# A change to a kernel

A Trainium2 kernel in raw Bass. Each change is traced through the code before it is run; then its result is given, and at the end why.

## The inputs

From the reference program:

~~~python
kernel_name = 'mk_gnn_ffn_d2_gnn_r8_2d706c'
~~~

The reference program's inputs, by name, type and shape:

~~~text
x: float32 [1536, 512]
src: int32 [49152]
dst: int32 [49152]
L0_gnn_img_feats: float32 [64, 36, 1024]
L0_gnn_Wf: float32 [512, 256]
L0_gnn_bf: float32 [256]
L0_gnn_Wi: float32 [1024, 256]
L0_gnn_bi: float32 [256]
L0_gnn_Wa: float32 [256, 1]
L0_gnn_ba: float32 [1]
L0_gnn_Wn: float32 [512, 512]
L0_gnn_bn: float32 [512]
L0_gnn_Wim: float32 [1024, 512]
L0_gnn_bim: float32 [512]
L0_gnn_Wap: float32 [1024, 512]
L0_gnn_bap: float32 [512]
L0_ffn_router_w: float32 [512, 8]
L0_ffn_w1: float32 [8, 512, 256]
L0_ffn_b1: float32 [8, 256]
L0_ffn_w2: float32 [8, 256, 512]
L0_ffn_b2: float32 [8, 512]
L0_ffn_gamma: float32 [8, 512]
L0_ffn_beta: float32 [8, 512]
L1_gnn_w_self: float32 [512, 512]
L1_gnn_w_neigh: float32 [512, 512]
L1_gnn_bias: float32 [512]
L1_gnn_gamma: float32 [512]
L1_gnn_beta: float32 [512]
~~~

## The kernel

This version passes the check below. Parts that the changes do not touch are left out, as marked.

~~~python
from contextlib import ExitStack
import concourse.bass as bass
from concourse import mybir
ALU = mybir.AluOpType
ACT = mybir.ActivationFunctionType
F32 = mybir.dt.float32
F32R = mybir.dt.float32r
BF16 = mybir.dt.bfloat16
I32 = mybir.dt.int32
U32 = mybir.dt.uint32
U16 = mybir.dt.uint16
I16 = mybir.dt.int16
AX_X = mybir.AxisListType.X
P = 128
RSQRT_MAGIC = 1597463007.0
TOPK = 2
EXACT = 4096
GNN_EPS = 1e-5
EXPERT_EPS = 1e-6
def gnn_moe_kernel(nc, x, src, dst, img, wf, bf, wi, bi, wa, ba, wn, bn, wim, bim, wap, bap,
                   router, w1, b1, w2, b2, ffn_gamma, ffn_beta,
                   w_self, w_neigh, l1_bias, l1_gamma, l1_beta, out, xf_dram, y_dram):
    N, D = x.shape
    NB = N // P
    DC = D // P
    NJ = N // 512
    JB = 512 // P
    EC = src.shape[1]
    KI, R = img.shape[1], img.shape[2]
    PJ = wf.shape[1]
    PC = PJ // P
    NE, F = w1.shape[0], w1.shape[2]
    FC = F // P
    NCH = (N * TOPK + NE * (P - 1)) // P
    SW = 32
    CT, CW = 4, 32
    RB = R // 2
    NQ = N // CT
    OWN_BANKS = (4, 5, 6, 7)
    AHEAD = 2
    BETA_BANKS = (5, 6, 1, 2, 7, 3, 6, 7, 6, 7, 6, 7)
    GC = 4
    EG = EC // GC
    WIN = 24
    XS = 4
    XG = NJ
    GB = NB // XG
    GROUPS = ((0, 2), (2, 4), (4, 6), (6, 8), (8, 10), (10, 11), (11, 12))
    ROUTE_BANKS = (4, 4, 4, 4, 4, 2, 3)
    XR, TR = 4, 2
    PAIR = 2
    ALU_GROUPS = ((0, 4), (4, 8), (8, 12))
    HB = 8
    assert 3 * EG == 8 * R and R % 3 == 0 and PC == 2 and NCH <= SW and D == 512 and NJ == 3 and NCH == 31
    with ExitStack() as ctx:
        def sb(name, shape, dt=F32):
            return ctx.enter_context(nc.sbuf_tensor(name, shape, dt))
        def sem(name):
            return ctx.enter_context(nc.semaphore(name))
        ps = ctx.enter_context(nc.psum_tensor("ps", [P, 8, 512], F32))
        AX = 0
        AW = AX + NB * D
        AH = AW + NE * DC * F
        AT = AH + NB * D
        AN = AT + NB * D
        def beneath(name, start, size):
            with ExitStack() as place:
                if start:
                    place.enter_context(nc.sbuf_tensor(name + "_before", [P, start], F32))
                return place.enter_context(nc.sbuf_tensor(name, [P, size], F32R))
# ... lines 71 to 76 left out
        def at(start, size):
            return arena[:, start:start + size]
# ... lines 79 to 107 left out
        work_r = beneath("work_r", 0, 6656)
        work = sb("work", [P, 6656])
# ... lines 110 to 118 left out
        OC = 2 * GC
        WW = NB * WIN
        def pair_rows(start, n, pairs):
            return at(start, n * pairs).bitcast(I16).rearrange("p (a n c) -> p a n c", a=pairs, c=2)
        num_win = pair_rows(AH, WW, 1)
        oh_win = [pair_rows(AH + (k + 1) * WW * OC // 2, WW, GC).bitcast(BF16) for k in range(4)]
        oh_lo = [pair_rows((AW, AH - DC * PJ)[k // 2] + (k % 2) * P * OC // 2, P, GC).bitcast(BF16) for k in range(4)]
        assert P * OC == DC * PJ and 5 * WW * OC // 2 <= NB * D and DC * (2 * PJ + 3 * D) <= NE * DC * F
        RA = R + 1
        att_all = work[:, 0:NB * RA].rearrange("p (b r) -> p b r", b=NB)
        att = att_all[:, :, 0:R]
        wa_col = work[:, 0:4 * CW].rearrange("p (m r) -> p m r", m=PC)
        logits_T = at(AN, 2 * NQ).rearrange("p (h n) -> p h n", h=2)
        att_red = work[:, 448:448 + NB]
        att_inv = work[:, 464:464 + NB]
        attT = work[:, 512:512 + N]
        gate_T = work_r[:, 4096:4096 + N]
        xb = work[:, 1024:2048].rearrange("p (b d) -> p b d", b=2)
        xsT = work[:, 2048:3072].rearrange("p (b c n) -> p b c n", b=2, c=DC)
        hbT = work[:, 3584:3584 + 2 * F].rearrange("p (b c n) -> p b c n", b=2, c=FC)
        yt = work[:, 4096:5120].rearrange("p (b d) -> p b d", b=2)
        yu = work[:, 5120:6144].rearrange("p (b d) -> p b d", b=2)
        l1g_row = work[:, 0:D]
        l1b_row = work[:, D:2 * D]
        cfb = [work_r[:, a:a + NB * P].rearrange("p (b n) -> p b n", b=NB) for a in (3584, 3584 + NB * P)]
        cf = [work_r[:, a:a + NB * P].rearrange("p (b n) -> p b n", b=NB) for a in (5120, 2048)]
        into = at(AN + NB * D - N, N)
        hot = work[:, 1024:1024 + 4 * 48].rearrange("p (b c) -> p b c", b=4)
# ... lines 147 to 150 left out
        is_act = work[:, 1408:1408 + 2 * NB].rearrange("p (b k) -> p b k", b=NB)
        nib_i = work[:, 1440:1440 + NB * 3].bitcast(I32).rearrange("p (b c) -> p b c", b=NB)
        val_i = work[:, 1488:1488 + NB].bitcast(I32)
        shift_i = work[:, 1504:1504 + 2 * NB].bitcast(I32).rearrange("p (b k) -> p b k", b=NB)
        shift_f = work[:, 1536:1536 + 2 * NB].rearrange("p (b k) -> p b k", b=NB)
# ... lines 156 to 186 left out
        img_out = work[:, 4608:4608 + D]
# ... lines 188 to 196 left out
        over_bf = sb("over_bf", [P, 1], BF16)
        over = sb("over", [P, 1], I32)
        deg_inv = base_f[:, 0:NB]
        rw_sb = sb("rw_sb", [P, DC, NE])
        logits = sb("logits", [P, NB, NE])
        top_v = sb("top_v", [P, NB, 8])
        top_i = sb("top_i", [P, NB, 8], U32)
        top_f = sb("top_f", [P, TOPK, NB])
        gate_d = sb("gate_d", [P, NB])
        gate_e = sb("gate_e", [P, NB])
        gates = sb("gates", [P, TOPK, NB])
        sel = sb("sel", [P, TOPK, NB, NE])
        sel_bf = sb("sel_bf", [P, (2 * NB - 1) * NE], BF16)
        gate_w = sb("gate_w", [P, 2, NB, NE])
        gate_r = work_r[:, 4096 + N:4096 + N + NB * 4 * NE].rearrange("p (b k e) -> p b k e", b=NB, k=4)
        b1_col = sb("b1_col", [P, NE * FC])
        beta_sb = sb("beta_sb", [4 * NE, D])
        beta_r = sb("beta_r", [4 * NE, D], F32R)
        odd_part = work[:, 4496:4498]
        odd_i = work[:, 4498:4499].bitcast(I32)
        pos = work[:, 5216:5216 + NB * NE].rearrange("p (b e) -> p b e", b=NB)
        pos_t = work[:, 5120:5120 + NB * NE].rearrange("p (b e) -> p b e", b=NB)
        cnt_i = sb("cnt_i", [P, NE], I32)
        cnt_f = sb("cnt_f", [P, NE])
        end_f = sb("end_f", [P, NE])
        off_f = sb("off_f", [P, NE])
        one_f = sb("one_f", [P, NE])
        slot_f = sb("slot_f", [P, TOPK, NB])
        slot_i = sb("slot_i", [P, TOPK, NB], I32)
        slot_hi = sb("slot_hi", [P, TOPK, NB], I32)
        slot_lo = sb("slot_lo", [P, TOPK, NB], I32)
        lo_oh = work[:, 2560:2560 + NB * P].bitcast(BF16).rearrange("p (k b n) -> p k b n", k=TOPK, b=NB)
        hi_oh = work[:, 4096:4096 + NB * 2 * SW].bitcast(BF16).rearrange("p (k b n) -> p k b n", k=TOPK, b=NB)
# ... lines 230 to 245 left out
        gnnw_in = sem("gnnw_in")
        x_again = [sem(f"x_again{g}") for g in range(XG)]
        w1_in = sem("w1_in")
        w2_in = sem("w2_in")
        b1_in = sem("b1_in")
        b2_in = sem("b2_in")
        gamma_in = sem("gamma_in")
        l1w_in = sem("l1w_in")
        xf_out = [sem(f"xf_out{i}") for i in range(XR)]
        img_out_zero = sem("img_out_zero")
        img_out_ps = sem("img_out_ps")
        img_out_ready = sem("img_out_ready")
        g0_ps = sem("g0_ps")
        logits_read = sem("logits_read")
        consts_ready = sem("consts_ready")
        pool_order = sem("pool_order")
        dve_order = sem("dve_order")
        edge_oh = sem("edge_oh")
        edge_oh_used = sem("edge_oh_used")
        pass_out = sem("pass_out")
        src_k_ready = sem("src_k_ready")
        edges_f = sem("edges_f")
        base_ps = sem("base_ps")
        outside_ready = sem("outside_ready")
        outside_ps = sem("outside_ps")
# ... lines 271 to 275 left out
        counts_zero = sem("counts_zero")
        counts_ready = sem("counts_ready")
        scales_ready = sem("scales_ready")
        var_ready = sem("var_ready")
# ... lines 280 to 282 left out
        tr_sb = sem("tr_sb")
# ... lines 284 to 352 left out
        TR_X, TR_ATT = 0, NB
        TR_XF = TR_ATT + NJ
        TR_GATE = TR_XF + NB
# ... lines 356 to 361 left out
        def _(sp):
# ... lines 363 to 378 left out
            sp.wait_ge(img_out_zero, 1)
            sp.dma_start(img_out[R:RA, :], bap.rearrange("(o d) -> o d", o=1)).then_inc(gnnw_in, 16)
            sp.dma_start(rw_sb[:], router.rearrange("(k p) n -> p k n", p=P)).then_inc(gnnw_in, 16)
            sp.dma_start(b1_col[:], b1).then_inc(b1_in, 16)
# ... lines 383 to 389 left out
            for g in range(XG):
                sp.dma_start(x_sb[:, g * GB:(g + 1) * GB, :], xb_dram[:, g * GB:(g + 1) * GB, :]).then_inc(
                    x_again[g], 16)
            sp.wait_ge(h1_ps, DC * NJ)
            sp.dma_start(w1v[:, NE - 1:NE], w1d[:, NE - 1:NE]).then_inc(w1_in, 16)
            sp.wait_ge(out_ps, NB)
# ... lines 396 to 403 left out
            def store(j, b):
                sp.wait_ge(yg_ready, j + 1)
                sp.dma_start(y_dram[bass.ds(j * P, P), :], yu[:, b, :]).then_inc(y_out[b], 16)
# ... lines 407 to 428 left out
        def _(pool):
            pool.memset(counts[:].rearrange("p b n -> p (b n)").bitcast(F32), 0.0).then_inc(counts_zero, 1)
            pool.memset(img_out[0:RA, :], 0.0).then_inc(img_out_zero, 1)
            pool.memset(ident[:], 0.0).then_inc(pool_order, 1)
            pool.memset(before_bf[:], 0.0).then_inc(pool_order, 1)
            pool.memset(row0, 0.0).then_inc(pool_order, 1)
            pool.wait_ge(pool_order, 3)
            pool.memset(row0[0:1, :], 1.0).then_inc(consts_ready, 1)
            pool.affine_select(out=ident[:], in_=ident[:], compare_op=ALU.not_equal, fill=1.0, base=0,
                               pattern=[[-1, P]], channel_multiplier=1).then_inc(consts_ready, 1)
            pool.affine_select(out=before_bf[:], in_=before_bf[:], compare_op=ALU.is_ge, fill=1.0, base=0,
                               pattern=[[-1, P]], channel_multiplier=1).then_inc(consts_ready, 1)
            pool.memset(ones_bf[:], 1.0).then_inc(consts_ready, 1)
            pool.memset(count_max[:], 0.0).then_inc(consts_ready, 1)
            pool.iota(iota_n, pattern=[[1, N]], base=0, channel_multiplier=0).then_inc(consts_ready, 1)
            pool.iota(iota_i[:], pattern=[[1, P]], base=0, channel_multiplier=0).then_inc(consts_ready, 1)
            pool.iota(key_i, pattern=[[0, 3], [1, 16]], base=-32, channel_multiplier=0).then_inc(consts_ready, 1)
            pool.iota(iota_pi[:], pattern=[[1, 1]], base=0, channel_multiplier=1).then_inc(consts_ready, 1)
            def gather(j):
                if j == 0:
                    pool.wait_ge(tok_ready, 2)
                    for i in range(XR):
                        pool.wait_ge(xf_out[i], 16 * NB // XR)
                if j >= XS:
                    pool.wait_ge(xs_ps, j - XS + 1)
                    pool.wait_ge(xb_ready, j - XS + 1)
                pool.indirect_dma_start(out=xs[j % XS], out_offset=None, in_=xf_dram,
                                        in_offset=bass.IndirectOffsetOnAxis(tok[:, j:j + 1], 0)
                                        ).then_inc(xs_in[j % XS], 16)
            def scale(j):
                e = pool.value_load(chunk_e[0:1, j:j + 1], min_val=0, max_val=NE - 1)
                if j == 0:
                    pool.wait_ge(gamma_in, 16)
                pool.wait_ge(yu_ready, j + 1)
                pool.tensor_tensor(yu[:, j % 2, :], yu[:, j % 2, :], gamma_row[:, bass.ds(e * D, D)],
                                   ALU.mult).then_inc(yg_ready, 1)
# ... lines 465 to 490 left out
        def _(pe):
            mm = nc.tensor.matmul
            def turn(t, pieces):
                if t >= 2:
                    pe.wait_ge(tr_sb, t - 1)
                for to, fr in pieces:
                    last = nc.tensor.transpose(to, fr, ident[0:fr.shape[0], 0:fr.shape[0]])
                last.then_inc(tr_ps, 1)
            def turn_rows(t0, rows, n0, b0, b1):
                for b in range(b0, b1):
                    pe.wait_ge(xn_ready, n0 + b + 1)
                    bank = ps[:, 6 + (t0 + b) % 2, :]
                    turn(t0 + b, [(bank[:, c * P:(c + 1) * P], rows[:, b, c * P:(c + 1) * P]) for c in range(DC)])
            pe.wait_ge(consts_ready, 9)
            for j in range(NJ):
                turn_rows(TR_X, xn, 0, j * JB, (j + 1) * JB)
                if j == NJ - 1:
                    pe.wait_ge(edges_f, 1)
                    pe.wait_ge(tr_sb, TR_X + NB)
                    mm(ps[:, 7, 0:EG], row0, dst_f[:, 0:EC:GC], start=True, stop=True).then_inc(base_ps, 1)
                    pe.wait_ge(img_in, 64)
                    for m in range(PC):
# ... lines 513 to 516 left out
                pe.wait_ge(attw_in, 48)
                pe.wait_ge(tr_sb, TR_X + (j + 1) * JB)
                for m in range(PC):
                    t = j * PC + m
# ... lines 521 to 532 left out
            pe.wait_ge(outside_ready, 1)
            mm(ps[:, 7, EG:EG + 1], ones_bf[:], outside_bf[:], start=True, stop=True).then_inc(outside_ps, 1)
            pe.wait_ge(loose_ready, 1)
            pe.wait_ge(proj_sb, PC * NJ)
            pe.wait_ge(wa_spread, 1)
            def logits_part(r, m):
                pe.wait_ge(tanh_sb, PC * r + m + 1)
                h, k = r // RB, r % RB
                for t in range(CT):
                    last = mm(ps[t * CW:(t + 1) * CW, h, 0:NQ], wa_col[:, m, CW - 1 - k:2 * CW - 1 - k],
                              tanh_t[r % 3][:, m, t * NQ:(t + 1) * NQ], start=(k == 0 and m == 0),
                              stop=(k == RB - 1 and m == PC - 1))
                last.then_inc(att_ps, 1)
            def window_chunk(g, pair, q):
                if q % OC == 0:
                    pe.wait_ge(win_oh, pair + 1)
                if q % GC == 0:
                    pe.wait_ge(win_bank_free, g + 1)
                a, c = q % OC // 2, q % 2
                last = mm(ps[:, 2 + (q // GC) % 4, 0:WW], oh_lo[pair % 4][:, a, :, c],
                          oh_win[pair % 4][:, a, :, c], start=(q % GC == 0), stop=(q % GC == GC - 1))
                if q % GC == GC - 1:
                    last.then_inc(win_ps, 1)
# ... lines 556 to 561 left out
            def count_chunk(k, c, b, start, stop):
                pe.wait_ge(edge_oh, k * EC + c + 1)
                for s in range(2):
                    for j in range(NJ):
                        last = mm(ps[:, 2 + s * NJ + j, :], oh_src[:, b, s * P:(s + 1) * P],
                                  oh_dst[:, b, j * 512:(j + 1) * 512], start=start, stop=stop)
                last.then_inc(edge_oh_used, 1)
# ... lines 569 to 589 left out
            for k in range(DC):
                last = mm(ps[0:RA, 6, :], ctx_T[:, k, :], wap_sb[:, k, :], start=(k == 0), stop=(k == DC - 1))
            last.then_inc(img_out_ps, 1)
            pe.wait_ge(win_bank_free, EG + 4)
            for t in range(DC * NJ):
                j, m = t // DC, t % DC
                if t >= 4:
                    pe.wait_ge(h1_sb, t - 3)
                for k in range(DC):
                    last = mm(ps[:, 2 + t % 4, :], wn_sb[:, k, m * P:(m + 1) * P], xT[:, k, j * 512:(j + 1) * 512],
                              start=(k == 0), stop=(k == DC - 1))
                last.then_inc(h1_ps, 1)
            pe.wait_ge(over_flag, 1)
            mm(ps[:, 1, 0:1], ones_bf[:], over_bf[:], start=True, stop=True)
            for d in range(NB):
                last = mm(ps[:, 1, 16 + d:17 + d], into[:, d * P:(d + 1) * P], one_f[:, 0:1], start=True, stop=True)
            last.then_inc(over_ps, 1)
            pe.wait_ge(att_ready, 1)
            pe.wait_ge(img_out_ready, 1)
            for j in range(NJ):
                bank = ps[0:RA, 6 + (TR_ATT + j) % 2, :]
                turn(TR_ATT + j, [(bank[:, i * P:(i + 1) * P], att_all[:, j * JB + i, :]) for i in range(JB)])
            for b in range(NB):
                pe.wait_ge(h1_sb, DC * (b // JB + 1))
                if b < 4:
                    pe.wait_ge(h1_sb, DC * (NJ - 1) + b + 1)
                else:
                    pe.wait_ge(lo_ready, b - 3)
                for k in range(DC):
                    last = mm(ps[:, 2 + b % 4, :], hT[:, k, b * P:(b + 1) * P], wap_sb[:, k, :], start=(k == 0),
                              stop=(k == DC - 1))
                last.then_inc(g0_ps, 1)
            pe.wait_ge(over_ready, 1)
            n_over = pe.value_load(over[0:1, 0:1], min_val=0, max_val=P)
            def message(d):
                bank = ps[:, d % 4, :]
                if d >= 4:
                    pe.wait_ge(out_read, d - 3)
                mm(bank, attT[0:RA, d * P:(d + 1) * P], img_out[0:RA, :], start=True, stop=False)
                for k in range(DC):
                    mm(bank, hT[:, k, d * P:(d + 1) * P], wap_sb[:, DC + k, :], start=False, stop=False)
                pe.wait_ge(cf_ready, d + 1)
                for b in range(NB):
                    if b == NB - 1:
                        with pe.If(n_over > 0):
                            pe.wait_ge(lo_ready, NB)
                            pe.wait_ge(rest_ready, d + 1)
                            for r in range(NB):
                                for rows in (rows_hi, rows_lo[0]):
                                    last = mm(bank, cf_rest0[:, r, :], rows[:, r, :], start=False, stop=False)
                            last.then_inc(rest_used, 1)
                    if d == 0:
                        pe.wait_ge(lo_ready, b + 1)
                    mm(bank, cf[d % 2][:, b, :], rows_hi[:, b, :], start=False, stop=False)
                    last = mm(bank, cf[d % 2][:, b, :], rows_lo[0][:, b, :], start=False, stop=(b == NB - 1))
                last.then_inc(out_ps, 1)
            def turn_group(g0, g1):
                for b in range(g0, g1):
                    pe.wait_ge(xn_ready, NB + b + 1)
                    bank = ps[:, 6 + (TR_XF + b) % 2, :]
                    turn(TR_XF + b, [(bank[:, c * P:(c + 1) * P], xn2[:, b % XR, c * P:(c + 1) * P]) for c in range(DC)])
            def route_group(g0, g1):
                g = [a for a, _ in GROUPS].index(g0)
                if ROUTE_BANKS[g] < 4:
                    pe.wait_ge(out_read, g1)
                elif g > 0:
                    pe.wait_ge(logits_read, g)
                for b in range(g0, g1):
                    pe.wait_ge(tr_sb, TR_XF + b + 1)
                    for k in range(DC):
                        last = mm(ps[:, ROUTE_BANKS[g], b * NE:(b + 1) * NE], xT2[:, b % TR, k, :], rw_sb[:, k, :],
                                  start=(k == 0), stop=(k == DC - 1))
                last.then_inc(router_ps, 1)
            pe.wait_ge(tr_sb, TR_ATT + NJ)
            for d in range(NB):
                message(d)
                if d >= 2 and d % 2 == 0:
                    turn_group(d - 2, d)
                if d >= 3 and d % 2 == 1:
                    route_group(d - 3, d - 1)
            for b in (NB - 2, NB - 1):
                turn_group(b, b + 1)
                route_group(b, b + 1)
            pe.wait_ge(sel_ready, 1)
            for s in range(NB):
                mm(ps[:, 1, 0:NB * NE], before_bf[:] if s == 0 else ones_bf[:],
                   sel_bf[:, (NB - 1 - s) * NE:(2 * NB - 1 - s) * NE], start=(s == 0), stop=(s == NB - 1))
# ... lines 677 to 688 left out
            for j in range(NJ):
                bank = ps[0:4 * NE, 6 + (TR_GATE + j) % 2, :]
                turn(TR_GATE + j, [(bank[:, i * P:(i + 1) * P], gate_r[:, j * JB + i].rearrange(
                    "p k e -> p (k e)").bitcast(F32)) for i in range(JB)])
            pe.wait_ge(tr_sb, TR_GATE + NJ)
            def gate_beta(b0, b1):
                for b in range(b0, b1):
                    if BETA_BANKS[b] in BETA_BANKS[:b]:
                        pe.wait_ge(beta_read, b - BETA_BANKS[:b][::-1].index(BETA_BANKS[b]))
                    mm(ps[:, BETA_BANKS[b], :], gate_T[0:4 * NE, b * P:(b + 1) * P], beta_r[:],
                       start=True, stop=True).then_inc(beta_ps, 1)
            pe.wait_ge(tok_ready, 2)
            gate_beta(0, 6)
            pe.wait_ge(w2_in, 16)
            def turn_tokens(j, u, turns, free):
                b = u % 2
                pe.wait_ge(xs_in[u % XS], 16 * (turns + 1))
                if free is not None:
                    pe.wait_ge(xs_T, free)
                for c in range(DC):
                    last = nc.tensor.transpose(ps[:, 4 + b, c * P:(c + 1) * P], xs[u % XS][:, c * P:(c + 1) * P], ident[:])
                last.then_inc(xs_ps, 1)
            def expert_of(j):
                return pe.value_load(chunk_e[0:1, bass.ds(j, 1)], min_val=0, max_val=NE - 1)
            def hidden(j, b, free):
                pe.wait_ge(w1_taken, j + 1)
                pe.wait_ge(xs_T, j + 1)
                if free is not None:
                    pe.wait_ge(hidT_sb, free)
                for c in range(FC):
                    for k in range(DC):
                        last = mm(ps[:, b, c * P:(c + 1) * P], w1_now[b][:, k * F + c * P:k * F + (c + 1) * P],
                                  xsT[:, b, k, :], start=(k == 0), stop=(k == DC - 1))
                last.then_inc(hid_ps, 1)
            def expert_out(j, b, free):
                e = expert_of(j)
                pe.wait_ge(hidT_sb, j + 1)
                if free is not None:
                    pe.wait_ge(yt_ready, free)
                for k in range(FC):
                    last = mm(ps[:, 2 + b, :], hbT[:, b, k, :], w2_sb[:, bass.ds(e * (FC * D) + k * D, D)],
                              start=(k == 0), stop=(k == FC - 1))
                last.then_inc(y_ps, 1)
            def expert_step(n, u, turns, more=True):
                hidden(n + u, u % 2, n + (u - 1))
                if more:
                    turn_tokens(n + (u + 1), u + 1, turns, n + u)
                expert_out(n + (u - 1), 1 - u % 2, n + (u - 2) if u > 1 else None)
# ... lines 737 to 754 left out
            def neigh(b):
                pe.wait_ge(tr_sb, TR_X3 + b + 1)
                if b >= 4:
                    pe.wait_ge(lo_ready, NB + b - 3)
                for k in range(DC):
                    last = mm(ps[:, b % 4, :], xT[:, k, b * P:(b + 1) * P], wg_sb[:, k, :], start=(k == 0),
                              stop=(k == DC - 1))
                last.then_inc(g_ps, 1)
            def turn_block(b):
                pe.wait_ge(xn_ready, 2 * NB + b + 1)
                bank = ps[:, 6 + (TR_X3 + b) % 2, :]
                turn(TR_X3 + b, [(bank[:, c * P:(c + 1) * P], xn3[:, b % 4, c * P:(c + 1) * P]) for c in range(DC)])
            def own(b):
                if b >= 4:
                    pe.wait_ge(l1_read, b - 3)
                for k in range(DC):
                    last = mm(ps[:, OWN_BANKS[b % 4], :], xT[:, k, b * P:(b + 1) * P], ws_sb[:, k, :], start=(k == 0),
                              stop=(k == DC - 1))
                last.then_inc(own_ps, 1)
# ... lines 774 to 795 left out
            pe.wait_ge(l1w_in, 64)
            pe.wait_ge(tr_sb, TR_X3 + NB)
            for b in range(AHEAD):
                own(b)
# ... lines 800 to 805 left out
        def _(act):
            def evac(to, fr):
                return nc.scalar.activation(to, fr, ACT.Copy)
            def apply_norm(to, fr, b):
                return nc.scalar.activation(to[:, b, :], fr[:, b, :], ACT.Identity, bias=shift[:, b:b + 1],
                                            scale=rstd[:, b:b + 1])
            def turned_out(t0, b, to):
                act.wait_ge(tr_ps, t0 + b + 1)
                evac(to, ps[:, 6 + (t0 + b) % 2, :].rearrange("p (c n) -> p c n", c=DC)).then_inc(tr_sb, 1)
            def roots(n, g0, g1):
                act.wait_ge(var_ready, n + 1)
                nc.scalar.activation(nt_a[:, g0:g1], var_e[:, g0:g1], ACT.Sqrt).then_inc(root_ready, 1)
            def norm_span(j):
                roots(j, j * JB, (j + 1) * JB)
                act.wait_ge(scales_ready, j + 1)
                for b in range(j * JB, (j + 1) * JB):
                    apply_norm(xn, x_sb, b).then_inc(xn_ready, 1)
# ... lines 823 to 832 left out
            act.wait_ge(img_bias_ready, 1)
            act.wait_ge(proj_sb, PC * NJ)
            def tanh_region(r, u, before):
                for m in range(PC):
                    if before is not None:
                        act.wait_ge(att_ps, PC * 3 * before + (PC * u + m + 1))
                    nc.scalar.activation(tanh_t[u][:, m, :], node_proj[:, m, :], ACT.Tanh,
                                         bias=img_bias[:, m, bass.ds(r, 1)]).then_inc(tanh_sb, 1)
# ... lines 841 to 851 left out
            def h1_tile(t):
                j, m = t // DC, t % DC
                act.wait_ge(h1_ps, t + 1)
                nc.scalar.activation(hT[:, m, j * 512:(j + 1) * 512], ps[:, 2 + t % 4, :], ACT.Identity,
                                     bias=bn_sb[:, m:m + 1]).then_inc(h1_sb, 1)
# ... lines 857 to 860 left out
            nc.scalar.activation(att, att, ACT.Exp).then_inc(att_exp, 1)
            for t in range(DC, DC * NJ):
                h1_tile(t)
            def count_tile(d):
                if d >= 2:
                    act.wait_ge(out_ps, d - 1)
                evac(cf[d % 2], counts[:, :, d * P:(d + 1) * P]).then_inc(cf_ready, 1)
            act.wait_ge(counts_ready, 1)
            act.wait_ge(img_out_ps, 1)
            count_tile(0)
            count_tile(1)
            for j in range(NJ):
                t = TR_ATT + j
                act.wait_ge(tr_ps, t + 1)
                evac(attT[0:RA, j * 512:(j + 1) * 512], ps[0:RA, 6 + t % 2, :]).then_inc(tr_sb, 1)
            for b in range(NB):
                act.wait_ge(g0_ps, b + 1)
                evac(rows_hi[:, b, :], ps[:, 2 + b % 4, :]).then_inc(hi_ready, 1)
            def norm_group(g0, g1):
                act.wait_ge(scales_ready, XG + [a for a, _ in GROUPS].index(g0) + 1)
                for b in range(g0, g1):
                    if b >= XR:
                        act.wait_ge(tr_ps, TR_XF + b - XR + 1)
                        act.wait_ge(xf_out[b % XR], 16 * (b // XR))
                    nc.scalar.activation(xn2[:, b % XR, :], x_sb[:, b, :], ACT.Identity, bias=shift[:, b:b + 1],
                                         scale=rstd[:, b:b + 1]).then_inc(xn_ready, 1)
                for b in range(g0, g1):
                    act.wait_ge(xn_ready, NB + b + 1)
                    act.dma_start(xf_blocks[:, b, :], xn2[:, b % XR, :]).then_inc(xf_out[b % XR], 16)
            def turned_group(g0, g1):
                for b in range(g0, g1):
                    if b >= TR:
                        g = [a for a, _ in GROUPS].index((b - TR) // 2 * 2 if b - TR < NB - 2 else b - TR)
                        act.wait_ge(router_ps, g + 1)
                    turned_out(TR_XF, b, xT2[:, b % TR])
# ... lines 896 to 907 left out
            def tokens_out(j, b, free):
                act.wait_ge(xs_ps, j + 1)
                if free is not None:
                    act.wait_ge(hid_ps, free)
                evac(xsT[:, b], ps[:, 4 + b, :].rearrange("p (c n) -> p c n", c=DC)).then_inc(xs_T, 1)
            def hidden_out(j, b, free):
                e = act.value_load(chunk_e[0:1, bass.ds(j, 1)], min_val=0, max_val=NE - 1)
                act.wait_ge(hid_ps, j + 1)
                if free is not None:
                    act.wait_ge(y_ps, free)
                for c in range(FC):
                    last = nc.scalar.activation(hbT[:, b, c, :], ps[:, b, c * P:(c + 1) * P], ACT.Relu,
                                                bias=b1_col[:, bass.ds(e * FC + c, 1)])
                last.then_inc(hidT_sb, 1)
            def root(j, b):
                act.wait_ge(yv_ready, j + 1)
                nc.scalar.activation(e_mv[:, b, 3:4], e_mv[:, b, 2:3], ACT.Sqrt).then_inc(sd_ready, 1)
            def take_w1(j, b, free):
                e = act.value_load(chunk_e[0:1, bass.ds(j, 1)], min_val=0, max_val=NE - 1)
                if free is not None:
                    act.wait_ge(hid_ps, free)
                evac(w1_now[b], w1_sb[:, bass.ds(e * (DC * F), DC * F)]).then_inc(w1_taken, 1)
            def step(n, u, more=2):
                hidden_out(n + u, u % 2, n + (u - 1))
                if more > 0:
                    tokens_out(n + (u + 1), 1 - u % 2, n + u)
                if more > 1:
                    take_w1(n + (u + 2), u % 2, n + (u + 1))
                root(n + (u - 1), 1 - u % 2)
# ... lines 937 to 941 left out
            for j in range(NJ):
                t = TR_GATE + j
                act.wait_ge(tr_ps, t + 1)
                evac(gate_T[0:4 * NE, j * 512:(j + 1) * 512], ps[0:4 * NE, 6 + t % 2, :]).then_inc(tr_sb, 1)
            tokens_out(0, 0, None)
            act.wait_ge(b1_in, 16)
# ... lines 948 to 962 left out
            def norm_pair(g):
                roots(XG + g, PAIR * g, PAIR * (g + 1))
                act.wait_ge(scales_ready, n0 + g + 1)
                for b in range(PAIR * g, PAIR * (g + 1)):
                    if b >= 4:
                        act.wait_ge(tr_ps, TR_X3 + b - 3)
                    nc.scalar.activation(xn3[:, b % 4, :], x_sb[:, b, :], ACT.Identity, bias=shift[:, b:b + 1],
                                         scale=rstd[:, b:b + 1]).then_inc(xn_ready, 1)
            def high_part(b):
                act.wait_ge(g_ps, b + 1)
                evac(rows_hi[:, b, :], ps[:, b % 4, :]).then_inc(hi_ready, 1)
            def count_block(d):
                if d >= 2:
                    act.wait_ge(l1_ps, d - 1)
                evac(cfb[d % 2], counts[:, :, d * P:(d + 1) * P]).then_inc(cfb_ready, 1)
# ... lines 978 to 1003 left out
        def _(dve):
            order = [0]
            v = nc.vector
            def link(ins):
                order[0] += 1
                ins.then_inc(dve_order, 1)
                dve.wait_ge(dve_order, order[0])
            def newton(to, var, tmp):
                link(v.tensor_tensor(tmp, to, to, ALU.mult))
                link(v.scalar_tensor_tensor(out=tmp, in0=tmp, scalar=-0.5, in1=var, op0=ALU.mult, op1=ALU.mult))
                link(v.scalar_tensor_tensor(out=to, in0=tmp, scalar=1.5, in1=to, op0=ALU.add, op1=ALU.mult))
            def rsqrt(to, var, tmp):
                link(v.tensor_scalar(tmp.bitcast(I32), var.bitcast(I32), 1, None, ALU.logical_shift_right))
                link(v.tensor_scalar(to.bitcast(I32), tmp.bitcast(I32), -1.0, RSQRT_MAGIC, ALU.mult, ALU.add))
                for _ in range(3):
                    newton(to, var, tmp)
            roots = [0]
            def row_scales(g0, g1, act_root=False):
                for b in range(g0, g1):
                    last = v.bn_aggr(mv[:, b, :], stats[:, b, :])
# ... lines 1024 to 1034 left out
                v.scalar_tensor_tensor(out=shift[:, g0:g1], in0=mv[:, g0:g1, 0], scalar=-1.0, in1=rstd[:, g0:g1],
                                       op0=ALU.mult, op1=ALU.mult).then_inc(scales_ready, 1)
            def row_norms(g0, g1, act_root=False):
                for b in range(g0, g1):
                    last = v.bn_stats(stats[:, b, :], x_sb[:, b, :])
                link(last)
                row_scales(g0, g1, act_root)
# ... lines 1042 to 1070 left out
            def window_rows(pair, k):
                for to, n, of in ((oh_lo[k], P, lo_16), (oh_win[k], WW, win_16)):
                    pairs = of[:, bass.ds(OC * pair, OC)].rearrange("p (a c) -> p a c", c=2)
                    last = v.tensor_tensor(to, num_win[:, :, 0:n, :].to_broadcast([P, GC, n, 2]),
                                           pairs.unsqueeze(2).to_broadcast([P, GC, n, 2]), ALU.is_equal)
                last.then_inc(win_oh, 1)
            def window_add(g, u):
                base = dve.value_load(base_i[0:1, bass.ds(g, 1)], min_val=0, max_val=N - WIN)
                dve.wait_ge(win_ps, g + 1)
                dve.wait_ge(win_bank_free, g + 4)
                at_base = counts[:, :, bass.ds(base, WIN)]
                v.tensor_tensor(at_base, at_base, ps[:, 2 + u % 4, 0:WW].rearrange("p (b w) -> p b w", w=WIN),
                                ALU.add).then_inc(win_bank_free, 1)
# ... lines 1084 to 1096 left out
            dve.wait_ge(counts_zero, 1)
            dve.wait_ge(proj_sb, PC * NJ)
            v.memset(nt_b[:, 0:1], 0.0).then_inc(win_bank_free, 4)
            dve.wait_ge(num_ready, 1)
            window_rows(0, 0)
            window_rows(1, 1)
            def window_turn(i, more=True):
                for u in range(8):
                    if u % 2 == 0 and (more or u < 4):
                        window_rows(4 * i + (u // 2 + 2), (u // 2 + 2) % 4)
                    window_add(8 * i + u, u)
# ... lines 1108 to 1111 left out
            def edge_rows(k, c, b):
                v.tensor_scalar(oh_src[:, b, :], iota_n[:, 0:2 * P], src_k[:, bass.ds(c, 1)], None, ALU.is_equal)
                v.tensor_scalar(oh_dst[:, b, :], iota_n, dst_f[:, bass.ds(c, 1)], None,
                                ALU.is_equal).then_inc(edge_oh, 1)
            n_loose = dve.value_load(loose[0:1, 0:1], min_val=0, max_val=P)
            with dve.If(n_loose > 0):
# ... lines 1118 to 1133 left out
                dve.wait_ge(pass_out, NB // 2)
            v.memset(nt_b[:, 0:1], 0.0).then_inc(counts_ready, 1)
            dve.wait_ge(gnnw_in, 96)
            v.tensor_copy(ctx_T[:, :, R], bim_sb[:]).then_inc(img_ctx_ready, 1)
            dve.wait_ge(attw_in, 48)
            dve.wait_ge(logits_turned, 1)
            v.memset(att_all[:, :, R:RA], 1.0)
            att_of = att.rearrange("p (t c) r -> p t c r", t=CT)
            for h in range(2):
                rows = ps[:, h, 0:NQ].rearrange("p (c t r) -> p t c r", c=NQ // P, t=CT)
                last = v.tensor_scalar(att_of[:, :, :, h * RB:(h + 1) * RB], rows[:, :, :, 0:RB], ba_sb[:, 0:1], None,
                                       ALU.add)
            link(last)
            link(v.tensor_reduce(att_red, att, AX_X, ALU.max))
            v.tensor_tensor(att, att, att_red.unsqueeze(2).to_broadcast([P, NB, R]),
                            ALU.subtract).then_inc(att_shift, 1)
            dve.wait_ge(img_out_ps, 1)
            v.tensor_tensor(img_out[0:RA, :], img_out[0:RA, :], ps[0:RA, 6, :], ALU.add).then_inc(img_out_ready, 1)
            dve.wait_ge(counts_ready, 1)
            link(v.tensor_reduce(into, counts[:].rearrange("p b n -> p n b"), AX_X, ALU.add))
            link(v.tensor_reduce(count_max[:], into, AX_X, ALU.max))
            v.tensor_scalar(over_bf[:], count_max[:], float(EXACT), None, ALU.is_gt).then_inc(over_flag, 1)
            dve.wait_ge(att_exp, 1)
            link(v.tensor_reduce(att_red, att, AX_X, ALU.add))
            link(v.reciprocal(att_inv, att_red))
            v.tensor_tensor(att, att, att_inv.unsqueeze(2).to_broadcast([P, NB, R]),
                            ALU.mult).then_inc(att_ready, 1)
            dve.wait_ge(over_ps, 1)
            v.tensor_copy(over[:], ps[:, 1, 0:1]).then_inc(over_ready, 1)
            link(v.tensor_scalar(deg_inv, ps[:, 1, 16:16 + NB], 1.0, None, ALU.max))
            v.reciprocal(deg_inv, deg_inv)
            def rest_tile(d):
                with dve.If(n_over > 0):
                    dve.wait_ge(cf_ready, d + 1)
                    if d >= 1:
                        dve.wait_ge(rest_used, d)
                    v.tensor_tensor(cf_rest0, counts[:, :, d * P:(d + 1) * P], cf[d % 2].bitcast(F32),
                                    ALU.subtract).then_inc(rest_ready, 1)
            for b in range(NB):
                dve.wait_ge(hi_ready, b + 1)
                v.tensor_tensor(rows_lo[0][:, b, :], ps[:, 2 + b % 4, :], rows_hi[:, b, :].bitcast(F32),
                                ALU.subtract).then_inc(lo_ready, 1)
            dve.wait_ge(over_ready, 1)
            n_over = dve.value_load(over[0:1, 0:1], min_val=0, max_val=P)
            rest_tile(0)
            dve.wait_ge(beta_in, 64)
            v.tensor_scalar(odd_i, iota_pi[:], NE.bit_length() - 1, 1, ALU.logical_shift_right, ALU.bitwise_and)
            link(v.tensor_copy(beta_r[:], beta_sb[:]))
            v.tensor_copy(odd_part[:, 0:1], odd_i)
            link(v.tensor_tensor(beta_sb[:], beta_sb[:], beta_r[:].bitcast(F32), ALU.subtract))
            v.tensor_scalar(odd_part[:, 1:2], odd_part[:, 0:1], -1.0, 1.0, ALU.mult, ALU.add)
            link(v.tensor_scalar(beta_sb[:], beta_sb[:], odd_part[0:4 * NE, 0:1], None, ALU.mult))
            v.scalar_tensor_tensor(out=beta_r[:], in0=beta_r[:].bitcast(F32), scalar=odd_part[0:4 * NE, 1:2],
                                   in1=beta_sb[:], op0=ALU.mult, op1=ALU.add).then_inc(beta_ready, 1)
            v.tensor_copy(iota_b, iota_f[:])
# ... lines 1189 to 1280 left out
            def shifted(b0, b1):
                for b in range(b0, b1):
                    dve.wait_ge(beta_ps, b + 1)
                    v.tensor_tensor(x_sb[:, b, :], x_sb[:, b, :], ps[:, BETA_BANKS[b], :],
                                    ALU.add).then_inc(beta_read, 1)
            shifted(0, 6)
            def residual(j, b):
                dve.wait_ge(y_ps, j + 1)
                dve.wait_ge(xb_ready, j + 1)
                v.tensor_tensor(yt[:, b, :], ps[:, 2 + b, :], xb[:, b, :], ALU.add).then_inc(yt_ready, 1)
                dve.wait_ge(yt_ready, j + 1)
                v.bn_stats(e_stats[:, b, :], yt[:, b, :]).then_inc(es_ready, 1)
                dve.wait_ge(es_ready, j + 1)
                v.memset(nt_b[:, 0:1], 0.0)
                v.bn_aggr(e_mv[:, b, 0:2], e_stats[:, b, :]).then_inc(em_ready, 1)
                dve.wait_ge(em_ready, j + 1)
                v.tensor_scalar(e_mv[:, b, 2:3], e_mv[:, b, 1:2], EXPERT_EPS, None, ALU.add).then_inc(yv_ready, 1)
            def scaled(j, b, half):
# ... lines 1299 to 1310 left out
                v.tensor_scalar(yu[:, b, :], yt[:, b, :], e_mv[:, b, 0:1], e_mv[:, b, 7:8],
                                ALU.subtract, ALU.mult).then_inc(yu_ready, 1)
            shifted(6, NB)
            residual(0, 0)
# ... lines 1315 to 1328 left out
            def low_part(b):
                dve.wait_ge(hi_ready, NB + b + 1)
                v.tensor_tensor(rows_lo[1][:, b, :], ps[:, b % 4, :], rows_hi[:, b, :].bitcast(F32),
                                ALU.subtract).then_inc(lo_ready, 1)
            for g in range(NB // PAIR):
                g0, g1 = PAIR * g, PAIR * (g + 1)
# ... lines 1335 to 1380 left out
            def rest_block(d):
                with dve.If(n_over > 0):
                    dve.wait_ge(cfb_ready, d + 1)
                    if d >= 1:
                        dve.wait_ge(rest1_used, d)
                    v.tensor_tensor(cf_rest1, counts[:, :, d * P:(d + 1) * P], cfb[d % 2].bitcast(F32),
                                    ALU.subtract).then_inc(rest1_ready, 1)
            def sum_block(b):
                h = hn[:, b % HB, :]
                dve.wait_ge(own_ps, b + 1)
                link(v.tensor_tensor(h, ps[:, OWN_BANKS[b % 4], :], row_bias[:], ALU.add))
                dve.wait_ge(l1_ps, b + 1)
                v.scalar_tensor_tensor(out=h, in0=ps[:, b % 4, :], scalar=deg_inv[:, b:b + 1], in1=h,
                                       op0=ALU.mult, op1=ALU.add).then_inc(l1_read, 1)
                dve.wait_ge(l1_read, b + 1)
                if b + 1 < NB:
                    rest_block(b + 1)
                return v.bn_stats(stats[:, b, :], h)
            def mark(ins):
                order[0] += 1
                ins.then_inc(dve_order, 1)
                return order[0]
# ... lines 1403 to 1442 left out
_OUTS = [((1536, 512), 'float32')]
def kernel(**inputs):
# ... lines 1445 to 1448 left out
    def cols(a):
        return np.asarray(a).reshape(-1, 128).T
# ... lines 1451 to 1469 left out
    for name, a in laid.items():
        a = np.ascontiguousarray(a)
        arrays[f"in_{name}_dram"] = a
        args.append(nc.dram_tensor(f"in_{name}_dram", a.shape, mb.dt.from_np(a.dtype), kind="ExternalInput").ap())
    for i, (shape, dtype) in enumerate(_OUTS):
        dt = mb.dt.from_np(np.dtype(dtype))
        args.append(nc.dram_tensor(f"out_{i}_dram", shape, dt, kind="ExternalOutput").ap())
    args.append(nc.dram_tensor("tokens_dram", (1536, 512), mb.dt.float32, kind="Internal").ap())
    args.append(nc.dram_tensor("expert_rows_dram", (31 * 128, 512), mb.dt.float32, kind="Internal").ap())
# ... lines 1479 to 1482 left out
~~~

## The check

Each version is built for the chip and then run in the instruction-level simulator with its race detector on. The run must end, and the outputs must be finite and agree with the reference within bounds. A version can fail by a data race, a semaphore race, a deadlock, NaN or inf, wrong values, a read of memory that it has not written, or a refusal by the build. The simulator fills memory that was never written with NaN and refuses most reads of bytes that still belong to an earlier tile. The race detector takes semaphore waits and drains, with what follows from them, as order. Queue order serves between TensorE's matmuls and transposes, except in the row-tile case below; on another engine it does not order a compute instruction's write after an earlier compute instruction's read, whatever the distance. It also counts as data races, when nothing orders them, two engines on one PSUM bank and 32-partition quadrant, reads included; two matmuls from different row tiles of one tiling mode into one bank and quadrant; and two Pool instructions in which different Q7 cores both read or both write the same 16 partitions, the cores being counted from each operand's start partition. A wait on an engine's compute instruction covers its earlier compute instructions. Most reads of SBUF or PSUM bytes last written under another tensor's name are refused, padding included.

## Change 1, to the kernel above

~~~diff
--- before.py
+++ after.py
@@ -131,7 +131,9 @@
         logits_T = at(AN, 2 * NQ).rearrange("p (h n) -> p h n", h=2)
         att_red = work[:, 448:448 + NB]
         att_inv = work[:, 464:464 + NB]
-        attT = work[:, 512:512 + N]
+        RU = 64
+        attT = work_r[:, 512:512 + N]
+        img_r = work_r[:, 3584:3584 + 2 * D].rearrange("p (k d) -> p k d", k=2)
         gate_T = work_r[:, 4096:4096 + N]
         xb = work[:, 1024:2048].rearrange("p (b d) -> p b d", b=2)
         xsT = work[:, 2048:3072].rearrange("p (b c n) -> p b c n", b=2, c=DC)
@@ -255,6 +257,8 @@
         img_out_zero = sem("img_out_zero")
         img_out_ps = sem("img_out_ps")
         img_out_ready = sem("img_out_ready")
+        pads_zero = sem("pads_zero")
+        att_lo = sem("att_lo")
         g0_ps = sem("g0_ps")
         logits_read = sem("logits_read")
         consts_ready = sem("consts_ready")
@@ -444,6 +448,9 @@
             pool.iota(iota_i[:], pattern=[[1, P]], base=0, channel_multiplier=0).then_inc(consts_ready, 1)
             pool.iota(key_i, pattern=[[0, 3], [1, 16]], base=-32, channel_multiplier=0).then_inc(consts_ready, 1)
             pool.iota(iota_pi[:], pattern=[[1, 1]], base=0, channel_multiplier=1).then_inc(consts_ready, 1)
+            pool.wait_ge(counts_ready, 1)
+            pool.memset(work_r[32:RU, 512:512 + N], 0.0).then_inc(pads_zero, 1)
+            pool.memset(work_r[32:RU, 3584:3584 + 2 * D], 0.0).then_inc(pads_zero, 1)
             def gather(j):
                 if j == 0:
                     pool.wait_ge(tok_ready, 2)
@@ -607,6 +614,8 @@
             pe.wait_ge(att_ready, 1)
             pe.wait_ge(img_out_ready, 1)
             for j in range(NJ):
+                if j >= 2:
+                    pe.wait_ge(att_lo, j - 1)
                 bank = ps[0:RA, 6 + (TR_ATT + j) % 2, :]
                 turn(TR_ATT + j, [(bank[:, i * P:(i + 1) * P], att_all[:, j * JB + i, :]) for i in range(JB)])
             for b in range(NB):
@@ -625,7 +634,8 @@
                 bank = ps[:, d % 4, :]
                 if d >= 4:
                     pe.wait_ge(out_read, d - 3)
-                mm(bank, attT[0:RA, d * P:(d + 1) * P], img_out[0:RA, :], start=True, stop=False)
+                for k in range(2):
+                    mm(bank, attT[0:RU + RA, d * P:(d + 1) * P], img_r[0:RU + RA, k, :], start=(k == 0), stop=False)
                 for k in range(DC):
                     mm(bank, hT[:, k, d * P:(d + 1) * P], wap_sb[:, DC + k, :], start=False, stop=False)
                 pe.wait_ge(cf_ready, d + 1)
@@ -661,6 +671,7 @@
                                   start=(k == 0), stop=(k == DC - 1))
                 last.then_inc(router_ps, 1)
             pe.wait_ge(tr_sb, TR_ATT + NJ)
+            pe.wait_ge(att_lo, NJ)
             for d in range(NB):
                 message(d)
                 if d >= 2 and d % 2 == 0:
@@ -872,6 +883,7 @@
             for j in range(NJ):
                 t = TR_ATT + j
                 act.wait_ge(tr_ps, t + 1)
+                act.wait_ge(pads_zero, 2)
                 evac(attT[0:RA, j * 512:(j + 1) * 512], ps[0:RA, 6 + t % 2, :]).then_inc(tr_sb, 1)
             for b in range(NB):
                 act.wait_ge(g0_ps, b + 1)
@@ -1148,7 +1160,15 @@
             v.tensor_tensor(att, att, att_red.unsqueeze(2).to_broadcast([P, NB, R]),
                             ALU.subtract).then_inc(att_shift, 1)
             dve.wait_ge(img_out_ps, 1)
-            v.tensor_tensor(img_out[0:RA, :], img_out[0:RA, :], ps[0:RA, 6, :], ALU.add).then_inc(img_out_ready, 1)
+            link(v.tensor_tensor(img_out[0:RA, :], img_out[0:RA, :], ps[0:RA, 6, :], ALU.add))
+            dve.wait_ge(pads_zero, 2)
+            for to in (0, RU):
+                last = v.tensor_copy(img_r[to:to + RA, 0, :], img_out[0:RA, :])
+            link(last)
+            for to in (0, RU):
+                last = v.tensor_tensor(img_r[to:to + RA, 1, :], img_out[0:RA, :], img_r[0:RA, 0, :].bitcast(F32),
+                                       ALU.subtract)
+            last.then_inc(img_out_ready, 1)
             dve.wait_ge(counts_ready, 1)
             link(v.tensor_reduce(into, counts[:].rearrange("p b n -> p n b"), AX_X, ALU.add))
             link(v.tensor_reduce(count_max[:], into, AX_X, ALU.max))
@@ -1169,6 +1189,11 @@
                         dve.wait_ge(rest_used, d)
                     v.tensor_tensor(cf_rest0, counts[:, :, d * P:(d + 1) * P], cf[d % 2].bitcast(F32),
                                     ALU.subtract).then_inc(rest_ready, 1)
+            for j in range(NJ):
+                t = TR_ATT + j
+                dve.wait_ge(tr_sb, t + 1)
+                v.tensor_tensor(attT[RU:RU + RA, j * 512:(j + 1) * 512], ps[0:RA, 6 + t % 2, :],
+                                attT[0:RA, j * 512:(j + 1) * 512].bitcast(F32), ALU.subtract).then_inc(att_lo, 1)
             for b in range(NB):
                 dve.wait_ge(hi_ready, b + 1)
                 v.tensor_tensor(rows_lo[0][:, b, :], ps[:, 2 + b % 4, :], rows_hi[:, b, :].bitcast(F32),
~~~

### Trace

1. The hunks, in order:
   - `attT` moves from `work` to `work_r`, same columns 512..2047. New `img_r` is `work_r` columns 3584..4607, two planes of 512. `RU = 64`.
   - New semaphores `pads_zero` and `att_lo`.
   - Pool: waits for `counts_ready`, then two memsets of partitions 32..63, over the `attT` and `img_r` columns.
   - PE turns of `att_all`: `att_lo` wait at j = 2.
   - PE `message`: one matmul becomes two, over rows 0..RU+RA.
   - PE: `att_lo` >= NJ before the messages.
   - ACT: `pads_zero` >= 2 before the `attT` evacuations.
   - DVE: `img_out` sum linked, then high and low parts into `img_r` at partitions 0 and 64.
   - DVE: three subtractions from banks 6 and 7 into `attT` rows from 64, incrementing `att_lo`.

2. Sizes. N = 1536 from `_OUTS`, so NB = 12 and NJ = 3. `att_all` takes NB·RA columns and `att_red` starts at 448, so RA is at most 37. R is even and divisible by 3; 36 fits exactly (444 columns). With RA = 37, the high parts sit in rows 0..36 and the low parts in 64..100, leaving pads 37..63. The Pool memset covers rows 32..63. The contraction is 101 rows. A smaller R would need rows below 32 to be zeroed, but 36 is the value that the layout points to.

3. Arithmetic. Does the pair of matmuls form the full product? Plane 0 holds the image high part in both halves, giving hi·hi + lo·hi. Plane 1 holds the image low part in both halves, giving hi·lo + lo·lo. Only k = 0 has `start=True`, and later terms accumulate. The sum is right, and both operands are F32R.

4. Legality. `img_r[64:101]` and `attT[64:101]` start at 64 with 37 partitions, within 128. In `v.tensor_tensor(img_r[to:to + RA, 1, :], img_out[0:RA, :], img_r[0:RA, 0, :]...)` both SBUF inputs start in quadrant 0, so the Trainium skill's VectorE warning about inputs in different quadrants does not apply. The `att_lo` subtraction has one PSUM and one SBUF input, which is allowed. Pool touches SBUF only.

5. Pads against data. Could the memset land over freshly written rows 32..36? ACT has `act.wait_ge(pads_zero, 2)` before its first `attT` write, and DVE has `dve.wait_ge(pads_zero, 2)` before its first `img_r` write. Both close it. Pool waits for `counts_ready`, which DVE posts before it reaches its own `pads_zero` wait, so no cycle is formed.

6. PSUM banks. TR_ATT = 12, so j = 0, 1, 2 use banks 6, 7, 6. DVE reads after `tr_sb` >= t + 1, hence after ACT's read of that bank. PE overwrites bank 6 at j = 2 only after `att_lo` >= 1. The `turn_group` transposes come after `pe.wait_ge(att_lo, NJ)`. Each bank is held apart. For j = 2, DVE needs `over_ps` to reach its loop, and PE posts it before these turns; there is no deadlock. Both new semaphores have monotonic counts: `pads_zero` from Pool only (2), `att_lo` from DVE only (3).

7. Same-engine order on DVE. The `img_out` sum is linked before the copies, the copies are linked before the subtractions, and `last` covers the earlier one. PE waits `img_out_ready` before the turns. This chain holds.

8. Who else uses columns 3584..4607 while `img_r` lives? `cf[1]` is 2048..3583 and ends exactly at the border; `cf[0]` is 5120..6655; `img_out` is 4608..5119. `cfb`, `hbT`, `gate_T` and `hi_oh` overlap but belong to later phases. Left over are `odd_part = work[:, 4496:4498]` and `odd_i = work[:, 4498:4499]`. These are columns 4496..4498, inside plane 1 of `img_r` (4096..4607) at plane columns 400..402, over all 128 partitions.

9. When are they written? DVE, after the `lo_ready` loop, `over_ready` and `rest_tile(0)`, waits only for `beta_in` and then runs `v.tensor_scalar(odd_i, iota_pi[:], ...)`, followed by `v.tensor_copy(odd_part[:, 0:1], odd_i)` and the write of `odd_part[:, 1:2]`. PE reads `img_r[0:RU + RA, 1, :]` in each `message(d)`, d = 0..11.
   Does any wait put the write after those reads? `hi_ready` >= 12 follows `g0_ps` = 12, which PE posts before `message(0)`. `over_ready` is DVE's own increment. `beta_in` is a load semaphore. The first PE increment after an `img_r` matmul is `out_ps` (or `rest_used`), and DVE waits for neither before `odd_i`; `rest_tile(0)` skips `rest_used` at d = 0.
   In the other direction, `message(0)` issues its `img_r` matmuls before `lo_ready` is waited for. The last waits ahead of them are `over_ready`, `tr_sb` >= 15 and `att_lo` >= 3, all met before the odd writes. Nothing orders either way.

10. Consequences by message. `message(0)` reads column 4498 in plane 1 unordered with DVE's write: a race on every schedule. Messages 1 and 2 wait for no `out_read` and, with `n_over` at 0, for nothing else that follows DVE's write, so they are unordered too. From `message(4)` the wait is `out_read` >= 1. That wait's DVE side is not printed, so whether it follows the odd writes is not claimed; if it does, those reads find bytes last written under `work`, which would be refused, or would otherwise give wrong values in columns 400..402. In the old code `attT` stopped at 2047 and `img_out` began at 4608, so 4496..4498 was clear.

11. Weighing. The arithmetic, pads, banks and new semaphores hold. The overlap of `img_r` with `odd_part` and `odd_i` is certain from printed lines. The first conflicting pair is PE's `message(0)` read and DVE's `odd_i` write, with no wait between them. A refused read of bytes under another name is second, since it needs a later message to come after that write. The forecast is a data race.

Verdict before the run: it fails with a data race (chance of passing: 4 in 100).

### Result

The version was refused by the build.

~~~text
AssertionError: memset: ap has dtype dt.float32r, which MEMSET cannot write (the compiler back end fails NEFF generation with NCC_IXCG864, an ISA check); memset a float32 bitcast of the access pattern instead, ap.bitcast(dt.float32), which fills it with the constant's float32 bits (a float32r matmul truncates the low 12 mantissa bits of whatever the tile holds)
  line 1504, in kernel: gnn_moe_kernel(nc, *args)
  line 432, in gnn_moe_kernel: @block.gpsimd
  line 452, in _: pool.memset(work_r[32:RU, 512:512 + N], 0.0).then_inc(pads_zero, 1)
~~~

## Trying a fix

The build stops at `pool.memset(work_r[32:RU, 512:512 + N], 0.0)`: `beneath` makes `work_r` a `float32r` tensor, and MEMSET cannot write that dtype. Change 1 set this off, and its next line repeats the slip over columns 3584..4607. Both need a float32 view, as `counts` already has; the tensor and its bytes stay the same. Steps 8 to 10 of the trace name a second fault: `odd_part` and `odd_i` inside `img_r`. They need columns free during the messages. `att_red`, from 448, is last read by the linked `reciprocal`, so three of its columns serve, and no new tensor is needed. The Pool wait on `counts_ready` also precedes DVE's wait for `logits_turned`; `att_shift` follows both, which keeps the memsets behind any attention reader of those columns likely to stand in left-out lines.

~~~diff
--- before.py
+++ after.py
@@ -215,6 +215,6 @@
         beta_sb = sb("beta_sb", [4 * NE, D])
         beta_r = sb("beta_r", [4 * NE, D], F32R)
-        odd_part = work[:, 4496:4498]
-        odd_i = work[:, 4498:4499].bitcast(I32)
+        odd_part = work[:, 448:450]
+        odd_i = work[:, 450:451].bitcast(I32)
         pos = work[:, 5216:5216 + NB * NE].rearrange("p (b e) -> p b e", b=NB)
         pos_t = work[:, 5120:5120 + NB * NE].rearrange("p (b e) -> p b e", b=NB)
@@ -449,7 +449,7 @@
             pool.iota(key_i, pattern=[[0, 3], [1, 16]], base=-32, channel_multiplier=0).then_inc(consts_ready, 1)
             pool.iota(iota_pi[:], pattern=[[1, 1]], base=0, channel_multiplier=1).then_inc(consts_ready, 1)
-            pool.wait_ge(counts_ready, 1)
-            pool.memset(work_r[32:RU, 512:512 + N], 0.0).then_inc(pads_zero, 1)
-            pool.memset(work_r[32:RU, 3584:3584 + 2 * D], 0.0).then_inc(pads_zero, 1)
+            pool.wait_ge(att_shift, 1)
+            pool.memset(work_r[32:RU, 512:512 + N].bitcast(F32), 0.0).then_inc(pads_zero, 1)
+            pool.memset(work_r[32:RU, 3584:3584 + 2 * D].bitcast(F32), 0.0).then_inc(pads_zero, 1)
             def gather(j):
                 if j == 0:
~~~

The float32 views give MEMSET a dtype it can write, and the zeros keep the name `work_r` for the matmuls. DVE posts `att_shift` before it waits for `pads_zero`, so no cycle forms. Columns 448..450 lie past `att_all` and below `attT`, and the last old read of `att_red`, the `reciprocal`, is linked. The main risk is a left-out view that uses columns 3584..4607 during the messages, or 448..450 after them; the printed code shows neither. Chance of passing: 66 in 100.

The patched version passed the check.

The patched version passed the check; it was not run on a chip. The float32 views cure the refusal and keep the whole change. No run tested the move of `odd_part` and `odd_i` alone. The wait on `att_shift` rests on a guess at left-out readers: it adds order that no printed line needs. The try was wrong to say that the printed code shows no view over 448..450 after the messages: `l1g_row = work[:, 0:D]` covers them. The lines that fill it are left out, so the safety of those columns there rests on the passing run.

## Why change 1 failed

The deciding rule comes from the message: a memset must be given an access pattern of a dtype that MEMSET can write, and the dtype that counts is the access pattern's own: a slice takes it from its tensor, and a bitcast changes it. The bitcast is harmless here, since zero has the same bits in both dtypes and loses nothing in a truncated mantissa. Before the change no printed memset wrote to `work_r`; the one on `img_out` fills a slice of the float32 `work`.

The refused version also carried the overlap of steps 8 to 10, which no run shows. Its rule is that a write and a read of the same bytes on two engines need a wait between them. Before the change no operand of `message` whose place is printed reached those columns.

On a chip. The build refuses this version, so no program exists and nothing reaches a chip.

The trace in hindsight. Step 4 went wrong. It judged legality by quadrants, PSUM inputs and Pool's reach ("Pool touches SBUF only") and did not set the memset's output dtype against the operation. Step 3 had already called both operands F32R. Step 5 took up the same memsets for order alone. The print offered a hint: the first Pool line bitcasts `counts` to `F32` before filling it.

Steps 8 and 9 found a real overlap in the printed lines, and the patched version does not have it, having moved both names to 448..450. Step 8's list was incomplete: `lo_oh` (2560..4095) and `yt` (4096..5119) also share columns with `img_r`, though they too belong to later phases. Step 11's forecast of a data race was false: the version was refused by the build, and a build refusal comes before any simulated race.

Step 2 left RA at "at most 37"; 12 · 37 = 444 fits below 448, and the value was not derived from a printed shape of `img`.

To carry over. When a change moves a buffer into a float32r tensor or adds a memset over one, check the dtype of the access pattern given to the memset, and look at whether the kernel's other fills bitcast first. Rank a build refusal ahead of any race found in the same version.
